# Perceiver: cross-attention, self-attention and expert layers over two batches

A Trainium2 kernel in Tile, and a series of changes to it. Each change is traced through the code, then its result is given.

The kernel runs a chain of cross-attention, self-attention and feed-forward layers on 256 latent tokens for each of two batches, with a context of 4096 rows per batch. Most projections split both operands into a high and a low part and take three matmuls in `mm3`, while weights arrive as 512-column tiles through `load_weight` (sync DMA into `raw`, then a split on ScalarE and GpSimd into `w`). `kv` projects the context's keys and values for the last cross-attention into DRAM, and `x3` walks eight steps, one per batch and group of four heads, in which `mh_apply` of one step is interleaved with `mh_shift` of the next; `then(b)` runs `a3` and `f3_attn` once a batch has its four groups. Every SBUF and PSUM tile belongs to a tag with a fixed number of slots, takes a slot at its first write in code order and gives it back after its last reader. Semaphores between engines are generated from these accesses, and `self.after` adds extra edges that hold a load or memset back until its stage.

## The kernel

This version passes the check below. Parts that the changes do not touch are left out, as marked.

~~~python
from contextlib import ExitStack
from functools import partial
import numpy as np
import concourse.bacc as bacc
import concourse.bass as bass
import concourse.tile as tile
from concourse import mybir
from concourse.bass_utils import run_bass_kernel_spmd
F32 = mybir.dt.float32
F32R = mybir.dt.float32r
BF16 = mybir.dt.bfloat16
U8 = mybir.dt.uint8
I32 = mybir.dt.int32
AF = mybir.ActivationFunctionType
ALU = mybir.AluOpType
AX = mybir.AxisListType
PSUM = bass.MemoryType.PSUM
DRAM = bass.MemoryType.DRAM
P = 128
B, S, D, L = 2, 256, 256, 4096
NTOK = B * S
NT = NTOK // P
QT = S // P
HEADS, HD = 16, 16
STRIP = 32
SLOT = 2048
BIG = 1.0e30
LEAST = -3.0e38
KEY_PARTS = (0, 1, 2, 0, 1, 0)
QUERY_PARTS = (0, 0, 0, 1, 1, 2)
STACK = 6 * HD
def rows128(m):
    r, n = m.shape
    return m.reshape(r // P, P, n).transpose(1, 0, 2)
def half_swapped(w):
    return np.roll(w.reshape(4, 2, 32, -1), 1, axis=1).reshape(w.shape)
def experts(w):
    return w.transpose(1, 0, 2).reshape(w.shape[1], -1)
def _slots():
    s = []
    def slot(*parts):
        s.append(parts)
    def cut(key, i):
        return lambda a: rows128(a[key].T)[:, :, i * 256 : (i + 1) * 256]
# ... lines 45 to 121 left out
SLOTS = _slots()
# ... lines 123 to 130 left out
PART_AT = _parts()
COLS = [
# ... lines 133 to 156 left out
ROWS = [
# ... lines 158 to 201 left out
def _places(sizes):
    at, places = 0, {}
    for name, n in sizes:
        places[name] = (at, n)
        at += n
    return places, at
COL_AT, NCOL = _places([(n, k) for n, k, _ in COLS])
ROW_AT, NROW = _places([(n, k) for n, k, _ in ROWS])
CONST_AT, NCONST = _places([(n, c.shape[1]) for n, c in _consts()])
def host_arrays(a):
# ... lines 212 to 222 left out
    return {
        "x": np.ascontiguousarray(a["x"].reshape(NTOK, D)),
        "ctx": np.ascontiguousarray(ctx),
        "ctxT": np.ascontiguousarray(ctx.T),
        "keep": np.ascontiguousarray(a["mask_BxS2_bk0"]),
        "drop": np.ascontiguousarray(a["mask_BxS2_ik0"]),
        "w": w,
        "cols": cols,
        "rows": np.concatenate([a[key].reshape(-1) for _, _, key in ROWS])[None, :],
        "consts": np.ascontiguousarray(np.concatenate([c for _, c in _consts()], axis=1)),
    }
def run(steps):
    for _ in steps:
        pass
class Pair:
    def __init__(self, h, l):
        self.h, self.l = h, l
    def __getitem__(self, k):
        return Pair(self.h[k], self.l[k])
    def rearrange(self, *a, **k):
        return Pair(self.h.rearrange(*a, **k), self.l.rearrange(*a, **k))
    def to_broadcast(self, shape):
        return Pair(self.h.to_broadcast(shape), self.l.to_broadcast(shape))
class Weight:
    def __init__(self, k, name):
        self.k, self.name = k, name
        self.slot, self.at, self.r, self.n = PART_AT[name]
        self.got = {}
    def __call__(self, c, lo=0, hi=None):
        a, b = c * self.n + lo, c * self.n + (self.n if hi is None else hi)
        i = a // 512
        assert (b - 1) // 512 == i
        if i not in self.got:
            self.got[i] = self.k.load_weight(self.slot, self.at + i * 512)
        return self.got[i][:, a - i * 512 : b - i * 512]
def f32(ap):
    return ap.bitcast(F32)
CLASSES = {
    "big": (4096, 12),
    "ctx": (4096, 4),
    "t4": (4096, 5),
    "pt": (4096, 2),
    "w": (4096, 11),
    "t2": (2176, 9),
    "raw": (2048, 3),
    "fill": (4096, 4),
    "fv": (2176, 3),
}
SIZE = {F32: 4, F32R: 4, BF16: 2, U8: 1, I32: 4}
class Perceiver:
    def __init__(self, ctx, tc, ins, out):
        self.tc, self.nc, self.ins, self.out = tc, tc.nc, ins, out
        self.n = 0
        pool = lambda name, **k: ctx.enter_context(tc.tile_pool(name=name, **k))
        self.pools = {c: pool(c, bufs=n) for c, (_, n) in CLASSES.items()}
        self.fix = pool("fix", bufs=1)
        self.xp = pool("x", bufs=2)
        self.rowp = pool("row", bufs=3)
        self.sm = pool("small", bufs=2)
        self.ps = {c: pool(f"ps_{c}", bufs=n, space=PSUM) for c, n in (("mm", 4), ("tp", 2), ("acc", 1), ("fill", 1))}
        self.dram = pool("dram", bufs=1, space=DRAM)
        self.flip, self.gate = 0, None
        self.wts = {}
    def t(self, pool, shape, tag, dt=F32, **k):
        self.n += 1
        return pool.tile(shape, dt, tag=tag, name=f"{tag}_{self.n}", **k)
    def tile(self, cls, shape, dt=F32):
        assert int(np.prod(shape[1:])) * SIZE[dt] <= CLASSES[cls][0], (cls, shape)
        return self.t(self.pools[cls], shape, cls, dt)
    def small(self, shape, tag, dt=F32, **k):
        return self.t(self.sm, shape, tag, dt, **k)
    def pair(self, cls, n=512):
        t = self.tile(cls, [P, 2, n], F32R)
        return Pair(t[:, 0, :], t[:, 1, :])
    def psum(self, cls="mm"):
        return self.t(self.ps[cls], [P, 512], cls)
    def psum2(self, cls="mm"):
        return self.psum(cls).rearrange("p (t d) -> p t d", t=2)
    def weight(self, name):
        if name not in self.wts:
            self.wts[name] = Weight(self, name)
        return self.wts[name]
    def load_weight(self, slot, at):
        raw = self.tile("raw", [P, 512])
        self.nc.sync.dma_start(raw, self.ins["w"][slot, :, at : at + 512])
        w = self.pair("w")
        self.split(w, raw)
        return w
    def col(self, name, i=0, n=1):
        at = COL_AT[name][0] + i
        return self.cols[:, at : at + n]
    def col_pair(self, name, i=0, n=1):
        at = COL_AT[name][0] + i
        return self.colp[:, at : at + n]
    def row(self, name, at=0, n=None):
        a, size = ROW_AT[name]
        n = n or size
        r = self.tile("t2", [P, n]) if n > 256 else self.t(self.rowp, [P, n], "row")
        load = self.nc.sync.dma_start(r, self.ins["rows"][0:1, a + at : a + at + n].to_broadcast([P, n]))
        if self.gate:
            self.after(load)
        return r
    def const(self, name, dst=None, at=0, n=None):
        a, size = CONST_AT[name]
        n = n or size
        c = self.t(self.fix, [P, n], f"c_{name}") if dst is None else dst
        load = self.nc.sync.dma_start(c, self.ins["consts"][:, a + at : a + at + n])
        if dst is not None:
            self.after(load)
        return c
    def after(self, inst, gate=None):
        gate = gate or self.gate
        self.tc.add_manual_dep(inst.ins, gate.ins.name, mybir.DependencyInfo(mybir.DependencyClass.Sync, mybir.DependencyReason.DATA), reason="not before its stage")
    def copy(self, out, in_):
        self.flip ^= 1
        if self.flip:
            self.nc.vector.tensor_copy(out, in_)
        else:
            self.nc.scalar.copy(out, in_)
    def split(self, dst, src, low=None):
        self.nc.scalar.copy(dst.h, src)
        (low or self.nc.gpsimd).tensor_tensor(dst.l, src, f32(dst.h), ALU.subtract)
    def split_v(self, dst, src):
        self.nc.vector.tensor_copy(dst.h, src)
        self.nc.gpsimd.tensor_tensor(dst.l, src, f32(dst.h), ALU.subtract)
    def split_ps(self, dst, ps, bias=None, scale=None):
        nc = self.nc
        if bias is not None:
# ... lines 351 to 358 left out
    def mm3(self, ps, a, b, start=True, stop=True, shared=False):
        mm = partial(self.nc.tensor.matmul, skip_group_check=shared)
        mm(ps, lhsT=a.h, rhs=b.h, start=start, stop=False)
        mm(ps, lhsT=a.h, rhs=b.l, start=False, stop=False)
        mm(ps, lhsT=a.l, rhs=b.h, start=False, stop=stop)
    def chain(self, ps, terms):
        for i, (a, b) in enumerate(terms):
            self.mm3(ps, a, b, i == 0, i == len(terms) - 1)
    def proj_t(self, ps, w, xT, m):
        self.chain(ps, [(w(c, m * P, (m + 1) * P), x) for c, x in enumerate(xT)])
    def proj(self, ps, xT, t, w, lo=0, hi=None):
        self.chain(ps, [(x[:, t * P : (t + 1) * P], w(c, lo, hi)) for c, x in enumerate(xT)])
    def proj_both(self, xT, w):
        ps = self.psum2()
        for t in range(QT):
            self.proj(ps[:, t, :], xT, t, w)
        return ps
    def power(self, out, in_, n):
        self.nc.gpsimd.tensor_tensor(out, in_, self.mhalf[:, :n], ALU.pow)
    def layernorm(self, x):
        nc = self.nc
        st = self.small([P, QT, 6], "bn_st")
        mv = self.small([P, QT, 2], "bn_mv")
        for i in range(QT):
            nc.vector.bn_stats(st[:, i, :], x[:, i, :])
            nc.vector.bn_aggr(mv[:, i, :], st[:, i, :])
        ve = self.small([P, QT], "bn_ve")
        nc.vector.tensor_scalar(ve, mv[:, :, 1], 1e-5, None, ALU.add)
        rs = self.small([P, QT], "bn_rs")
        self.power(rs, ve, QT)
        xn = self.tile("t2", [P, QT, D])
        for i in range(QT):
            self.gate = nc.vector.tensor_scalar(xn[:, i, :], x[:, i, :], mv[:, i, 0:1], rs[:, i : i + 1], ALU.subtract, ALU.mult)
        return xn
    def transposed(self, x, n=2, cls="t4", scale=None, bias=None):
        nc = self.nc
        out = []
        for c0 in range(0, n, 2):
            ps = self.psum2()
            for c in range(2):
                for i in range(QT):
                    nc.tensor.transpose(ps[:, c, i * P : (i + 1) * P], x[i][:, (c0 + c) * P : (c0 + c + 1) * P], self.eye)
            xT = self.pair(cls).rearrange("p (c n) -> p c n", c=2)
            if scale is None:
                self.split_ps(xT, ps)
            elif bias is None:
                for c in range(2):
                    self.split_ps(xT[:, c, :], ps[:, c, :], scale=self.col(scale, c0 + c))
            else:
                u = self.tile("t2", [P, 2, S])
                for c in range(2):
                    nc.vector.tensor_scalar(u[:, c, :], ps[:, c, :], self.col(scale, c0 + c), self.col(bias, c0 + c), ALU.mult, ALU.add)
                self.split(xT, u)
            out += [xT[:, 0, :], xT[:, 1, :]]
        return out
    @staticmethod
    def tiles(x):
        return [x[:, t, :] for t in range(QT)]
    def normed_t(self, x):
        return self.transposed(self.tiles(self.layernorm(x)))
    def proj_t_all(self, w, xT, bias=None, scale=None):
        out = self.pair("t4").rearrange("p (c n) -> p c n", c=2)
        ps = self.psum2()
# ... lines 422 to 428 left out
    @staticmethod
    def both(r):
        return r.unsqueeze(1).to_broadcast([P, 2, r.shape[1]])
    def new_x(self, b):
        return self.t(self.xp, [P, QT, D], f"x{b}")
    def add_row(self, x, row):
        xb = self.tile("t2", [P, QT, D])
        self.nc.gpsimd.tensor_tensor(xb, x, self.both(row), ALU.add)
        return xb
    def context_t(self, at):
        out = []
        for c in range(2):
            raw = self.tile("raw", [P, 512])
# ... lines 442 to 445 left out
    def x_queries(self, b, pre, scale):
# ... lines 447 to 452 left out
        qrow = self.tile("t2", [1, S])
# ... lines 454 to 460 left out
    def x_scores(self, b, queries, masked=False):
# ... lines 462 to 465 left out
        for k in range(8):
            at = b * L + k * 512
            cT = self.context_t(at)
            if masked:
                gone = self.tile("t2", [P, 512], U8)
                nc.sync.dma_start(gone, self.ins["keep"][b : b + 1, k * 512 : (k + 1) * 512].to_broadcast([P, 512]))
                nc.vector.tensor_scalar(gone, gone, 0.0, None, ALU.is_equal)
            if k % 2 == 0:
                s.append([self.tile("big", [P, 2, 512]) for q in range(QT)])
# ... lines 475 to 498 left out
    def x_values(self, b, s):
        nc = self.nc
        acc = self.psum2("acc")
        for k in range(0, L // P, 2):
            at = b * L + k * P
            raw = self.tile("raw", [P, 2, D])
# ... lines 505 to 519 left out
        return [oT[:, 0, :], oT[:, 1, :]]
    def scaled_plus(self, b, ps, ri, xb):
        y = self.new_x(b)
        for t in range(QT):
            self.nc.vector.scalar_tensor_tensor(y[:, t, :], ps[:, t, :], ri[:, t : t + 1], xb[:, t, :], ALU.mult, ALU.add)
        self.x[b] = y
    def x_plain_out(self, b, pre, oT, ri):
        xb = self.add_row(self.x[b], self.row(f"{pre}.bv"))
        self.scaled_plus(b, self.proj_both(oT, self.weight(f"{pre}.wv")), ri, xb)
    def x0_bias(self):
        ps = self.psum()
        self.chain(ps[:, :D], [(self.col_pair("x0.bv", c).to_broadcast([P, P]), self.weight("x0.wo")(c)) for c in range(2)])
        bo = self.t(self.fix, [P, D], "x0_bo")
        self.nc.vector.tensor_add(bo, ps[:, :D], self.row("x0.bo"))
        self.bo = bo
    def x0_out(self, b, oT, ri):
        xb = self.add_row(self.x[b], self.bo)
        cT = self.proj_t_all(self.weight("x0.wv"), oT)
        self.scaled_plus(b, self.proj_both(cT, self.weight("x0.wo")), ri, xb)
    def rmsnorm_t(self, x, scale):
        nc = self.nc
        ss = self.small([P, QT], "ss")
        xr = self.tile("t2", [P, QT, D])
# ... lines 543 to 549 left out
    def a0(self, b):
# ... lines 551 to 560 left out
        sq = self.tile("t2", [P, 2, S])
        nc.scalar.activation(sq, ps, AF.Square)
        qT = self.tile("t2", [P, 2, S])
        nc.scalar.activation(qT, sq, AF.Exp, scale=-0.5)
        kx = self.tile("t2", [P, QT, D])
        v = self.tile("t2", [P, QT, 2, P])
        for i in range(QT):
            ps = self.psum()
            self.proj(ps, xrT, i, wkv)
            sq = self.tile("t2", [P, 256])
# ... lines 571 to 573 left out
        kv = self.tile("t2", [P, 2, 256])
# ... lines 575 to 584 left out
        o = self.tile("t2", [P, QT, D])
# ... lines 586 to 601 left out
        y = self.tile("t2", [P, QT, D])
        u = self.tile("t2", [P, QT, D])
# ... lines 604 to 608 left out
        for m in range(4):
# ... lines 610 to 613 left out
            g = self.tile("t2", [P, S])
# ... lines 615 to 617 left out
        base = self.tile("t2", [P, QT, D])
        nc.gpsimd.tensor_tensor(base, x, y, ALU.add)
        ps = self.proj_both(hT, conv2)
        u = self.tile("t2", [P, QT, D])
# ... lines 622 to 625 left out
    def f0_in(self, b, h):
# ... lines 627 to 629 left out
        for m in range(8):
# ... lines 631 to 633 left out
            g = self.tile("t2", [P, 2, S])
# ... lines 635 to 639 left out
    def f0_mid(self, h, name, classes):
        nc = self.nc
        out = []
        for i in range(4):
# ... lines 644 to 648 left out
            for m in range(2):
                g = self.tile("t2", [P, NTOK])
# ... lines 651 to 655 left out
    def f0_out(self, b, h):
        nc = self.nc
        ps = self.proj_both([x[:, b * S : (b + 1) * S] for x in h], self.weight("f0.w3"))
        u = self.tile("t2", [P, QT, D])
# ... lines 660 to 663 left out
    def a1(self, b):
# ... lines 665 to 672 left out
        base = self.tile("t2", [P, QT, D])
# ... lines 674 to 679 left out
        p = self.tile("t2", [P, QT, S])
# ... lines 681 to 690 left out
        u = self.tile("t2", [P, QT, D])
# ... lines 692 to 695 left out
    def logits(self, xT, gate, bias=None):
# ... lines 697 to 699 left out
        lgT = self.tile("t2", [8, S])
# ... lines 701 to 711 left out
    def wide(v):
        return v.unsqueeze(2).to_broadcast([P, v.shape[1], 8])
# ... lines 714 to 725 left out
    def without(self, v, hot):
        out = self.small([P, v.shape[1], 8], "without")
        self.nc.vector.scalar_tensor_tensor(
            out.rearrange("p t e -> p (t e)"), hot.rearrange("p t e -> p (t e)"), -BIG, v.rearrange("p t e -> p (t e)"), ALU.mult, ALU.add
        )
        return out
    def f1_gates(self, b):
        nc = self.nc
        xnT = self.normed_t(self.x[b])
        top, hot = self.first_max(self.logits(xnT, "f1.gate"), "a")
        rw = self.small([P, QT], "rw")
        nc.scalar.activation(rw, top, AF.Sigmoid)
        g8 = self.small([P, QT, 8], "g8")
        nc.vector.tensor_mul(g8, hot, self.wide(rw))
        return xnT, g8
    def f1_up(self, xnT, g8):
        nc = self.nc
        wg, wu = self.weight("f1.wg"), self.weight("f1.wu")
        hs = [self.tile("big", [P, 8 * P]) for t in range(QT)]
        for q in range(2):
            for t in range(QT):
                psg, psu = self.psum(), self.psum()
                self.proj(psg, xnT, t, wg, q * 512, (q + 1) * 512)
                self.proj(psu, xnT, t, wu, q * 512, (q + 1) * 512)
                g = self.tile("t2", [P, 512])
                for j in range(4):
                    e, s = 4 * q + j, slice(j * P, (j + 1) * P)
                    ge = g8[:, t, e : e + 1]
                    nc.scalar.activation(g[:, s], psg[:, s], AF.Silu, scale=ge)
                    nc.vector.scalar_tensor_tensor(hs[t][:, e * P : (e + 1) * P], psu[:, s], ge, g[:, s], ALU.mult, ALU.mult)
        return hs
    def down(self, b, hT, weights):
        ps = self.psum2()
        for t in range(QT):
            self.chain(ps[:, t, :], [(x[:, t * P : (t + 1) * P], w) for x, w in zip(hT, weights)])
        y = self.new_x(b)
        self.nc.vector.tensor_add(y, ps, self.x[b])
        self.x[b] = y
    def f1_down(self, b, hs):
        wd = self.weight("f1.wd")
        self.down(b, self.transposed(hs, 8, "big"), [wd(e) for e in range(8)])
    def thirds(self, parts, v, tmp):
        nc = self.nc
        nc.scalar.copy(parts[0], v)
        nc.vector.tensor_tensor(tmp, v, parts[0], ALU.subtract)
        nc.vector.tensor_copy(parts[1], tmp)
        nc.vector.tensor_tensor(parts[2], tmp, parts[1], ALU.subtract)
    def parts_out(self, v, tag):
        parts = self.tile("t4", [P, 3, 2, S], BF16)
        self.thirds([parts[:, i, :, :] for i in range(3)], v, self.tile("t2", [P, 2, S]))
        dst = self.t(self.dram, [3, D, S], tag, BF16)
        self.nc.sync.dma_start(dst.rearrange("i (m p) t -> p i m t", p=P), parts)
        return dst
    def stack(self, rows, cls):
        halves = [self.tile(cls, [rows, HEADS // 2, S], BF16) for i in range(2)]
        for x in halves:
            self.after(self.nc.gpsimd.memset(x[STACK:rows, :, :], 1.0))
        return halves
    def fill(self, halves, src, order):
        for n, x in enumerate(halves):
            for i, c in enumerate(order):
                part = src[c, n * P : (n + 1) * P, :].rearrange("(h r) t -> r h t", r=HD)
                self.nc.sync.dma_start(x[i * HD : (i + 1) * HD, :, :], part)
    @staticmethod
    def head(halves):
        return lambda h: halves[h // 8][:, h % 8, :]
    def mh_queries(self, w, xT, bias, tag, cls):
        nc = self.nc
        ps = self.psum2()
        q = self.tile("t2", [P, 2, S])
        for m in range(2):
            self.proj_t(ps[:, m, :], w, xT, m)
            nc.vector.tensor_scalar(q[:, m, :], ps[:, m, :], self.col(bias, m), 0.25, ALU.add, ALU.mult)
        src = self.parts_out(q, tag)
        qs = self.stack(STACK + 4, cls)
        for x in qs:
            nc.gpsimd.memset(x[STACK : STACK + 3, :, :], 0.0)
        self.fill(qs, src, QUERY_PARTS)
        return qs
    def mh_shift(self, qs, g, keys, rows, nk, tags=("tp",)):
        nc = self.nc
        w = min(nk, 512)
        pm = self.small([P, 4, QT, nk // w], f"pm{nk}", bufs=2)
        query = self.head(qs)
        turn = 0
        for k in range(nk // w):
            for j in range(4):
                ps = None
                for t in range(QT):
                    if ps is None or w == 512:
                        ps = self.psum(tags[turn % len(tags)])
                        turn += 1
                    out = ps if w == 512 else ps[:, t * w : (t + 1) * w]
                    nc.tensor.matmul(out, lhsT=query(4 * g + j)[:rows, t * P : (t + 1) * P], rhs=keys(j, k * w, w), start=True, stop=True)
                    if w == 512:
                        nc.vector.reduce_max(pm[:, j, t, k : k + 1], ps, axis=AX.X)
                if w < 512:
                    nc.vector.reduce_max(pm[:, j, :, k], ps.rearrange("p (t n) -> p t n", t=QT), axis=AX.X)
            yield
        nm = self.small([P, 4 * QT], "mh_nm", bufs=2)
        nc.vector.tensor_reduce(nm, pm.rearrange("p j t k -> p (j t) k"), axis=AX.X, op=ALU.max, negate=True)
        parts = self.small([P, 3, 4 * QT], "mh_parts", BF16, bufs=2)
        tmp = self.small([P, 4 * QT], "mh_tmp", bufs=2)
        nc.vector.tensor_copy(parts[:, 0, :], nm)
        nc.vector.tensor_tensor(tmp, nm, parts[:, 0, :], ALU.subtract)
        nc.vector.tensor_copy(parts[:, 1, :], tmp)
        nc.vector.tensor_tensor(parts[:, 2, :], tmp, parts[:, 1, :], ALU.subtract)
        for jj in range(2):
            ps = self.psum("tp")
            for i in range(4):
                nc.tensor.matmul(ps[STACK : STACK + 3, i * P : (i + 1) * P], lhsT=parts[:, :, 4 * jj + i], rhs=self.eyeb, start=True, stop=True)
            h = 4 * g + 2 * jj
            self.copy(qs[h // 8][STACK : STACK + 3, h % 8 : h % 8 + 2, :], ps[STACK : STACK + 3, :].rearrange("p (j n) -> p j n", j=2))
    def mh_apply(self, qs, g, keys, rows, nk, v, o, cls, scale=1.0, acc="acc"):
        nc = self.nc
        acc = self.psum(acc)
        n = nk // P
        query = self.head(qs)
        for k in range(n):
            p = self.tile(cls, [P, 4, S])
            for hp in range(2):
                ps = self.psum2()
                for jj in range(2):
                    j = 2 * hp + jj
                    nc.tensor.matmul(ps[:, jj, :], lhsT=keys(j, k * P, P), rhs=query(4 * g + j)[:rows, :], start=True, stop=True)
                self.mark = nc.scalar.activation(p[:, 2 * hp : 2 * hp + 2, :], ps, AF.Exp, scale=scale)
            for j in range(4):
                nc.tensor.matmul(
                    acc[STRIP * j : STRIP * j + HD + 1, :S],
                    lhsT=v(k, j),
                    rhs=p[:, j, :],
                    start=k == 0,
                    stop=k == n - 1,
                )
            yield
        self.ot_turn ^= 1
        oT = self.ots[self.ot_turn]
        for j in range(4):
            self.copy(oT[STRIP * j : STRIP * j + HD + 1, :], acc[STRIP * j : STRIP * j + HD + 1, :S])
        ps = self.psum("tp")
        for t in range(QT):
            nc.tensor.transpose(ps[:, t * P : (t + 1) * P], oT[:, t * P : (t + 1) * P], self.eye)
        ps4 = ps[:, :S].rearrange("p (t j r) -> p t j r", t=QT, j=4)
        ri = self.small([P, QT, 4], "mh_ri")
        nc.vector.reciprocal(ri, ps4[:, :, :, HD])
        nc.vector.tensor_mul(
            o[:, :, g * 64 : (g + 1) * 64].rearrange("p t (j d) -> p t j d", j=4),
            ps4[:, :, :, :HD],
            ri.unsqueeze(3).to_broadcast([P, QT, 4, HD]),
        )
    def a2_merged(self):
        nc = self.nc
        wk, wv = self.weight("a2.wkT"), self.weight("a2.wv")
        u = self.tile("t2", [P, 2, P])
# ... lines 880 to 885 left out
    def a2(self, b):
# ... lines 887 to 893 left out
        q = self.tile("t2", [P, 2, S])
        nc.vector.tensor_copy(q, ps)
        sq = self.tile("t2", [P, 2, S])
# ... lines 897 to 901 left out
        norm = self.tile("t2", [HEADS, 2, S])
        nc.vector.tensor_copy(norm[:, 0, :], ps[:HEADS, :S])
        parts = self.tile("t2", [HEADS, 3, S], BF16)
# ... lines 905 to 913 left out
        v = self.tile("t2", [P, QT, HEADS, HD + 1])
# ... lines 915 to 918 left out
        o = self.tile("t2", [P, QT, D])
# ... lines 920 to 932 left out
    def f2_gates(self, b):
        nc = self.nc
        xnT = self.normed_t(self.x[b])
        lg = self.logits(xnT, "f2.gate", bias=self.row("f2.br"))
        v1, hot1 = self.first_max(lg, "a")
        v2, hot2 = self.first_max(self.without(lg, hot1), "b")
# ... lines 939 to 941 left out
        g1 = self.small([P, QT], "g1")
        nc.vector.tensor_scalar(g1, d, 1.0, None, ALU.add)
        nc.vector.reciprocal(g1, g1)
        g2 = self.small([P, QT], "g2")
# ... lines 946 to 948 left out
        h2 = self.small([P, QT, 8], "gh")
        nc.vector.tensor_mul(h2, hot2, self.wide(g2))
        nc.vector.tensor_add(g8, g8, h2)
        return xnT, g8
    def f2_up(self, xnT, g8):
        nc = self.nc
        w1, w3, s13 = self.weight("f2.w1"), self.weight("f2.w3"), self.weight("f2.s13")
        hs = [self.tile("big", [P, 8 * P]) for t in range(QT)]
        shared = self.tile("t2", [P, QT, 2 * P])
        for q in range(2):
            for t in range(QT):
                psg, psu = self.psum(), self.psum()
                self.proj(psg, xnT, t, w1, q * 512, (q + 1) * 512)
                self.proj(psu, xnT, t, w3, q * 512, (q + 1) * 512)
                g = self.tile("t2", [P, 512])
                nc.scalar.activation(g, psg, AF.Silu)
                for j in range(4):
                    e, s = 4 * q + j, slice(j * P, (j + 1) * P)
                    nc.vector.scalar_tensor_tensor(hs[t][:, e * P : (e + 1) * P], psu[:, s], g8[:, t, e : e + 1], g[:, s], ALU.mult, ALU.mult)
        for t in range(QT):
            ps = self.psum()
            self.proj(ps, xnT, t, s13)
            g = self.tile("t2", [P, 256])
            nc.scalar.activation(g, ps[:, :256], AF.Silu)
            nc.vector.tensor_mul(shared[:, t, :], ps[:, 256:], g)
        return hs, shared
    def f2_down(self, b, hs, shared):
        w2, s2 = self.weight("f2.w2"), self.weight("f2.s2")
        hT = self.transposed(hs, 8, "big") + self.transposed(self.tiles(shared), 2, "big")
        self.down(b, hT, [w2(e) for e in range(8)] + [s2(e) for e in range(2)])
    def kv_setup(self):
        nc = self.nc
        self.kd = [self.t(self.dram, [3, D, L], f"kd{b}", BF16) for b in range(B)]
        self.vd = [self.t(self.dram, [4, P, L // P, 4 * (HD + 1)], f"vd{b}") for b in range(B)]
        mi = self.tile("t2", [B * L // P, P], I32)
        nc.sync.dma_start(mi, self.ins["drop"].rearrange("b (k p) -> (b k) p", p=P))
        mf = self.tile("t2", [B * L // P, 4, P], BF16)
        nc.gpsimd.memset(mf, 1.0)
        nc.vector.tensor_scalar(mf[:, 3, :], mi, 0.0, -BIG, ALU.is_gt, ALU.mult)
        self.md = self.t(self.dram, [4, B, L], "md", BF16)
        nc.sync.dma_start(self.md.rearrange("r b (k p) -> (b k) r p", p=P), mf)
    def kv(self):
        nc = self.nc
        wk, wv = (self.weight(f"x3.{n}") for n in ("wk", "wv"))
        before = last = None
        for n in range(B * L // 256):
            b, at = n // (L // 256), n % (L // 256) * 256
            raw = self.tile("fv", [P, 2, 256])
            load = nc.sync.dma_start(raw, self.ins["ctxT"][:, n * 256 : (n + 1) * 256].rearrange("(c p) n -> p c n", p=P))
            if before is not None:
                self.after(load, before)
            cT = self.pair("fill").rearrange("p (c n) -> p c n", c=2)
            nc.vector.tensor_copy(cT.h, raw)
            nc.gpsimd.tensor_tensor(cT.l, raw, f32(cT.h), ALU.subtract)
            ps = self.psum2("fill")
            for m in range(2):
                self.chain(ps[:, m, :], [(wk(c, m * P, (m + 1) * P), cT[:, c, :]) for c in range(2)])
            part = self.tile("fill", [P, 2, 3, 256], BF16)
            tmp = self.tile("fv", [P, 2, 256])
            for m in range(2):
                bias = self.col("x3.bk", m)
                before = nc.scalar.activation(part[:, m, 0, :], ps[:, m, :], AF.Identity, bias=bias)
                nc.vector.scalar_tensor_tensor(tmp[:, m, :], ps[:, m, :], bias, part[:, m, 0, :], ALU.add, ALU.subtract)
            nc.vector.tensor_copy(part[:, :, 1, :], tmp)
            nc.gpsimd.tensor_tensor(part[:, :, 2, :], tmp, part[:, :, 1, :], ALU.subtract)
            for m in range(2):
                nc.sync.dma_start(self.kd[b].rearrange("i d n -> d i n")[m * P : (m + 1) * P, :, at : at + 256], part[:, m, :, :])
            ps = self.psum2("fill")
            for k in range(2):
                self.chain(ps[:, k, :], [(cT[:, c, k * P : (k + 1) * P], wv(c)) for c in range(2)])
            v = self.tile("fv", [P, 4, 2, 4, HD + 1])
            ones = nc.gpsimd.memset(v[:, :, :, :, HD], 1.0)
            if last is not None:
                self.after(ones, last)
            for k in range(2):
                last = nc.scalar.copy(v[:, :, k, :, :HD], ps[:, k, :].rearrange("p (g j d) -> p g j d", g=4, d=HD))
            nc.sync.dma_start(
                self.vd[b][:, :, at // P : at // P + 2, :].rearrange("g p k e -> p g k e"),
                v.rearrange("p g k j d -> p g k (j d)"),
            )
    def x3_keys(self, b, g, gate=None):
        nc = self.nc
        n = L // 4
        ks = [[self.tile("big", [STACK + 4, 2, n], BF16) for jj in range(2)] for i in range(4)]
        for i in range(4):
            cols = slice(i * n, (i + 1) * n)
            for jj in range(2):
                h, k = 4 * g + 2 * jj, ks[i][jj]
                for r, c in enumerate(KEY_PARTS):
                    part = self.kd[b][c, h * HD : (h + 2) * HD, cols].rearrange("(h r) n -> r h n", r=HD)
                    load = nc.sync.dma_start(k[r * HD : (r + 1) * HD, :, :], part)
                    if gate is not None:
                        self.after(load, gate)
                more = self.md[:, b, cols].unsqueeze(1).to_broadcast([4, 2, n])
                load = nc.sync.dma_start(k[STACK:, :, :], more)
                if gate is not None:
                    self.after(load, gate)
        return lambda j, at, w: ks[at // n][j // 2][:, j % 2, at % n : at % n + w]
    def x3_values(self, b, g, gate):
        vs = []
        for i in range(4):
            vs.append(self.tile("t2", [P, 8, 4, HD + 1]))
            self.after(self.nc.sync.dma_start(vs[i].rearrange("p k j d -> p k (j d)"), self.vd[b][g, :, 8 * i : 8 * i + 8, :]), gate)
        return lambda k, j: vs[k // 8][:, k % 8, j, :]
    def x3(self, then):
        nc = self.nc
        rows = STACK + 4
        bv = self.row("x3.bv")
        steps = [(b, g) for b in range(B) for g in range(4)]
        qs, xb, o, keys, vals = {}, {}, {}, {}, {}
        def ready(i):
            b, g = steps[i]
            if g == 0:
                xnT = self.normed_t(self.x[b])
                xb[b] = self.add_row(self.x[b], bv)
                qs[b] = self.mh_queries(self.weight("x3.wq"), xnT, "x3.bq", f"qd3{b}", "t4")
                o[b] = self.tile("t2", [P, QT, D])
            gate = self.gate if i == 0 else self.mark if i > 1 else None
            keys[i] = self.x3_keys(b, g, self.gate if i == 0 else None)
            vals[i] = self.x3_values(b, g, self.gate if i == 0 else self.mark)
            return self.mh_shift(qs[b], g, keys[i], rows, L)
        run(ready(0))
        for i, (b, g) in enumerate(steps):
            apply = self.mh_apply(qs[b], g, keys.pop(i), rows, L, vals.pop(i), o[b], "ctx")
            next(apply)
            shift = ready(i + 1) if i + 1 < len(steps) else iter(())
            for k, _ in enumerate(apply):
                if k % 4 == 1:
                    next(shift, None)
            run(shift)
            if g == 3:
                y = self.new_x(b)
                nc.gpsimd.tensor_tensor(y, o[b], xb[b], ALU.add)
                self.x[b] = y
                then(b)
    def a3(self, b):
        nc = self.nc
        ws = {f"a3.{n}": Weight(self, f"a3.{n}") for n in ("wq", "wqs", "wk", "wks", "wv", "wg", "wo")}
        gn = self.row("a3.gn")
        gw = gn.unsqueeze(1).to_broadcast([P, 4, P])
        xnT = self.normed_t(self.x[b])
        turn = self.const("turn", self.tile("t2", [P, 2 * S])).rearrange("p (i n) -> p i n", i=2)
        qT = self.tile("t2", [P, 2, S])
        kT = self.tile("t4", [P, 2, 2, S])
        self.after(nc.gpsimd.memset(kT[64:, 0, :, :], 0.0))
        self.after(nc.gpsimd.memset(kT[:64, 1, :, :], 0.0))
        for i, n in enumerate("qk"):
            ps = [self.psum2(), self.psum2()]
            for j, w in enumerate((f"a3.w{n}", f"a3.w{n}s")):
                for m in range(2):
                    self.proj_t(ps[j][:, m, :], ws[w], xnT, m)
            u, w = self.tile("t2", [P, 2, S]), self.tile("t2", [P, 2, S])
            nc.vector.tensor_mul(u, ps[0], self.both(turn[:, 0, :]))
            nc.vector.tensor_mul(w, ps[1], self.both(turn[:, 1, :]))
            if i == 0:
                nc.gpsimd.tensor_tensor(qT, u, w, ALU.add)
            else:
                nc.gpsimd.tensor_tensor(kT[:64, 0, :, :], u[:64], w[:64], ALU.add)
                nc.vector.tensor_tensor(kT[64:, 1, :, :], u[64:], w[64:], ALU.add)
        v, gg = self.tile("fill", [P, QT, 512]), self.tile("fill", [P, QT, 512])
        for i in range(QT):
            ps = self.psum()
            self.proj(ps, xnT, i, ws["a3.wv"])
            nc.vector.tensor_copy(v[:, i, :], ps)
            ps = self.psum()
            self.proj(ps, xnT, i, ws["a3.wg"])
            nc.scalar.activation(gg[:, i, :], ps, AF.Silu)
            g4 = gg[:, i, :].rearrange("p (h n) -> p h n", h=4)
            nc.gpsimd.tensor_tensor(g4, g4, gw, ALU.mult)
        on = self.tile("fill", [P, QT, 512])
        aT = []
        for h in range(4):
            decay = self.const("decay", self.tile("t2", [P, 512]), 512 * h, 512).rearrange("p (t n) -> p t n", t=2)
            c = h // 2
            ps = self.psum2()
            for t in range(QT):
                nc.tensor.matmul(ps[:, t, :], lhsT=kT[:, h % 2, c, t * P : (t + 1) * P], rhs=qT[:, c, :], start=True, stop=True)
            aT.append(self.tile("t2", [P, 2, S]))
            nc.vector.tensor_mul(aT[h], ps, decay)
        for t in range(QT):
# ... lines 1129 to 1132 left out
            sq = self.tile("t2", [P, 4, P])
            nc.scalar.activation(sq, ps, AF.Square)
            ss = self.small([P, 4], "ss3")
            nc.vector.reduce_sum(ss, sq, axis=AX.X)
            nc.vector.tensor_scalar(ss, ss, 1.0 / P, 1e-5, ALU.mult, ALU.add)
            rs = self.small([P, 4], "rs3")
            self.power(rs, ss, 4)
            u = self.tile("t2", [P, 4, P])
            nc.vector.tensor_mul(u, ps, rs.unsqueeze(2).to_broadcast([P, 4, P]))
            nc.gpsimd.tensor_tensor(on[:, t, :], u.rearrange("p h n -> p (h n)"), gg[:, t, :], ALU.mult)
        onT = self.transposed(self.tiles(on), 4)
        y = self.new_x(b)
        nc.vector.tensor_add(y, self.proj_both(onT, ws["a3.wo"]), self.x[b])
        self.x[b] = y
    def f3_attn(self, b):
        nc = self.nc
        rows = STACK + 3
        wk, wv, wo = (Weight(self, f"f3.{n}") for n in ("wk", "wv", "wo"))
        xn = self.layernorm(self.x[b])
        hT = self.transposed(self.tiles(self.layernorm(xn)), scale="f3.g1", bias="f3.c1")
        qs = self.mh_queries(Weight(self, "f3.wq"), hT, "f3.bq", f"qdf{b}", "fill")
        kk = self.tile("t2", [P, 2, S])
        ps = self.psum2()
        for m in range(2):
            self.proj_t(ps[:, m, :], wk, hT, m)
            nc.vector.tensor_scalar(kk[:, m, :], ps[:, m, :], self.col("f3.bk", m), None, ALU.add)
        src = self.parts_out(kk, f"kdf{b}")
        ks = self.stack(rows, "fill")
        self.fill(ks, src, KEY_PARTS)
        bv = self.row("f3.bv").rearrange("p (h d) -> p h d", d=HD)
        v = self.tile("t2", [P, QT, HEADS, HD + 1])
        self.after(nc.gpsimd.memset(v[:, :, :, HD], 1.0))
        ps = self.proj_both(hT, wv)
        for t in range(QT):
            nc.vector.tensor_add(v[:, t, :, :HD], ps[:, t, :].rearrange("p (h d) -> p h d", d=HD), bv)
        o = self.tile("t2", [P, QT, D])
        key = self.head(ks)
        for g in range(4):
            keys = lambda j, at, n, g=g: key(4 * g + j)[:, at : at + n]
            run(self.mh_shift(qs, g, keys, rows, S))
        for g in range(4):
            keys = lambda j, at, n, g=g: key(4 * g + j)[:, at : at + n]
            run(self.mh_apply(qs, g, keys, rows, S, lambda k, j: v[:, k, 4 * g + j, :], o, "ctx", acc="fill"))
        xb = self.add_row(xn, self.row("f3.bo"))
        oT = self.transposed(self.tiles(o))
        y = self.tile("t2", [P, QT, D])
        nc.vector.tensor_add(y, self.proj_both(oT, wo), xb)
        base = self.new_x(b)
        nc.gpsimd.tensor_tensor(base, self.x[b], y, ALU.add)
        h2 = self.layernorm(y)
        nc.vector.tensor_mul(h2, h2, self.both(self.row("f3.g2")))
        nc.gpsimd.tensor_tensor(h2, h2, self.both(self.row("f3.c2")), ALU.add)
        return h2, base
    def moe(self, h2s, base):
        nc = self.nc
        cap = P
        lg = self.small([P, NT, 8], "r_lg", bufs=1)
        for b in range(B):
            hT = self.transposed(self.tiles(h2s[b]))
            nc.vector.tensor_copy(lg[:, 2 * b : 2 * b + 2, :], self.logits(hT, "f3.gate"))
        sm = lambda tag, n=8: self.small([P, NT, n] if n > 1 else [P, NT], tag, bufs=1)
        mx = sm("r_mx", 1)
        nc.vector.reduce_max(mx, lg, axis=AX.X)
# ... lines 1196 to 1247 left out
        for i in range(NT):
            pm.append(self.tile("ctx", [P, 8, cap], F32R))
            gm = self.tile("t4", [P, 8, cap])
# ... lines 1251 to 1270 left out
        for e in range(8):
# ... lines 1272 to 1274 left out
            for half in range(2):
# ... lines 1276 to 1278 left out
                h = self.tile("t2", [P, 512])
# ... lines 1280 to 1289 left out
            u = self.tile("t2", [P, D])
# ... lines 1291 to 1297 left out
        for b in range(B):
# ... lines 1299 to 1302 left out
            o = self.tile("t2", [P, QT, D])
            nc.vector.tensor_add(o, ps, base[b])
            nc.sync.dma_start(self.out[b * S : (b + 1) * S, :].rearrange("(t p) d -> p t d", p=P), o)
    def setup(self):
# ... lines 1307 to 1332 left out
        for x in self.ots:
            nc.gpsimd.memset(x, 0.0)
    def x_layer(self, pre, scale, masked, out, then, between=None):
        q = [self.x_queries(b, pre, scale) for b in range(B)]
        s = [self.x_scores(b, q[b], masked) for b in range(B)]
        p = []
        for b in range(B):
            e, ri = self.x_exp(s[b])
            oT = self.x_values(b, e)
            out(b, oT, ri)
            if b == 0:
                then(0)
    def run(self):
        self.setup()
        self.kv_setup()
        self.x_layer("x0", 1.0 / 16.0, True, self.x0_out_first, self.a0)
        self.a0(1)
        h = []
        for b in range(B):
            self.f0_in(b, h)
        h = self.f0_mid(h, "h1", ("big", "ctx"))
        h = self.f0_mid(h, "h2", ("big", "big"))
        for b in range(B):
            self.f0_out(b, h)
        self.x_layer("x1", 1.0, False, lambda b, o, r: self.x_plain_out(b, "x1", o, r), self.a1)
        self.a1(1)
        g = [self.f1_gates(b) for b in range(B)]
        hs = [self.f1_up(*g[b]) for b in range(B)]
        for b in range(B):
            self.f1_down(b, hs[b])
        self.x_layer("x2", 4.0, False, lambda b, o, r: self.x_plain_out(b, "x2", o, r), lambda b: (self.a2_merged(), self.a2(b)))
        self.a2(1)
        g = [self.f2_gates(b) for b in range(B)]
        hs = [self.f2_up(*g[b]) for b in range(B)]
        for b in range(B):
            self.f2_down(b, *hs[b])
        self.kv()
        f = []
        def then(b):
            self.a3(b)
            f.append(self.f3_attn(b))
        self.x3(then)
        self.moe([x for x, _ in f], [x for _, x in f])
    def x0_out_first(self, b, oT, ri):
        if b == 0:
            self.x0_bias()
        self.x0_out(b, oT, ri)
def kernel(**inputs):
    arrays = host_arrays({k: np.asarray(v) for k, v in inputs.items()})
    nc = bacc.Bacc("TRN2", target_bir_lowering=False, num_devices=1)
    ins = {n: nc.dram_tensor(f"in_{n}", a.shape, mybir.dt.from_np(a.dtype), kind="ExternalInput").ap() for n, a in arrays.items()}
    out = nc.dram_tensor("out", (NTOK, D), F32, kind="ExternalOutput").ap()
# ... lines 1385 to 1389 left out
~~~

## The check

Each version is built for the chip and then run in the instruction-level simulator with its race detector on. The run must end, and the outputs must be finite and agree with the reference within bounds. A version can fail by a data race (a PSUM bank conflict among them), a semaphore race, a deadlock, NaN or inf, wrong values, a read of memory that it has not written, or a refusal by the build. The simulator fills memory that was never written with NaN and refuses most reads of bytes that still belong to an earlier tile. Tile gives a tile its slot at its first write; tiles of one tag take their slots in the order in which the code first writes them, while other ready work may be reordered; a deadlock over slots is found when the kernel is built.

## Change 1, to the kernel above

This one passes the check and is taken as given; some later changes start from it.

~~~diff
--- before.py
+++ after.py
@@ -244,8 +244,8 @@
     def to_broadcast(self, shape):
         return Pair(self.h.to_broadcast(shape), self.l.to_broadcast(shape))
 class Weight:
-    def __init__(self, k, name):
-        self.k, self.name = k, name
+    def __init__(self, k, name, cls="w"):
+        self.k, self.cls = k, cls
         self.slot, self.at, self.r, self.n = PART_AT[name]
         self.got = {}
     def __call__(self, c, lo=0, hi=None):
@@ -253,7 +253,7 @@
         i = a // 512
         assert (b - 1) // 512 == i
         if i not in self.got:
-            self.got[i] = self.k.load_weight(self.slot, self.at + i * 512)
+            self.got[i] = self.k.load_weight(self.slot, self.at + i * 512, self.cls)
         return self.got[i][:, a - i * 512 : b - i * 512]
 def f32(ap):
     return ap.bitcast(F32)
@@ -262,11 +262,11 @@
     "ctx": (4096, 4),
     "t4": (4096, 5),
     "pt": (4096, 2),
-    "w": (4096, 11),
-    "t2": (2176, 9),
+    "w": (4096, 9),
+    "t2": (2176, 8),
     "raw": (2048, 3),
-    "fill": (4096, 4),
-    "fv": (2176, 3),
+    "fill": (4096, 6),
+    "fv": (2176, 4),
 }
 SIZE = {F32: 4, F32R: 4, BF16: 2, U8: 1, I32: 4}
 class Perceiver:
@@ -279,7 +279,7 @@
         self.xp = pool("x", bufs=2)
         self.rowp = pool("row", bufs=3)
         self.sm = pool("small", bufs=2)
-        self.ps = {c: pool(f"ps_{c}", bufs=n, space=PSUM) for c, n in (("mm", 4), ("tp", 2), ("acc", 1), ("fill", 1))}
+        self.ps = {c: pool(f"ps_{c}", bufs=n, space=PSUM) for c, n in (("mm", 3), ("tp", 3), ("acc", 1), ("fill", 1))}
         self.dram = pool("dram", bufs=1, space=DRAM)
         self.flip, self.gate = 0, None
         self.wts = {}
@@ -302,10 +302,10 @@
         if name not in self.wts:
             self.wts[name] = Weight(self, name)
         return self.wts[name]
-    def load_weight(self, slot, at):
+    def load_weight(self, slot, at, cls):
         raw = self.tile("raw", [P, 512])
         self.nc.sync.dma_start(raw, self.ins["w"][slot, :, at : at + 512])
-        w = self.pair("w")
+        w = self.pair(cls)
         self.split(w, raw)
         return w
     def col(self, name, i=0, n=1):
@@ -740,7 +740,7 @@
         return xnT, g8
     def f1_up(self, xnT, g8):
         nc = self.nc
-        wg, wu = self.weight("f1.wg"), self.weight("f1.wu")
+        wg, wu = Weight(self, "f1.wg"), Weight(self, "f1.wu")
         hs = [self.tile("big", [P, 8 * P]) for t in range(QT)]
         for q in range(2):
             for t in range(QT):
@@ -762,7 +762,7 @@
         self.nc.vector.tensor_add(y, ps, self.x[b])
         self.x[b] = y
     def f1_down(self, b, hs):
-        wd = self.weight("f1.wd")
+        wd = Weight(self, "f1.wd")
         self.down(b, self.transposed(hs, 8, "big"), [wd(e) for e in range(8)])
     def thirds(self, parts, v, tmp):
         nc = self.nc
@@ -952,7 +952,7 @@
         return xnT, g8
     def f2_up(self, xnT, g8):
         nc = self.nc
-        w1, w3, s13 = self.weight("f2.w1"), self.weight("f2.w3"), self.weight("f2.s13")
+        w1, w3, s13 = Weight(self, "f2.w1"), Weight(self, "f2.w3"), Weight(self, "f2.s13")
         hs = [self.tile("big", [P, 8 * P]) for t in range(QT)]
         shared = self.tile("t2", [P, QT, 2 * P])
         for q in range(2):
@@ -973,11 +973,14 @@
             nc.vector.tensor_mul(shared[:, t, :], ps[:, 256:], g)
         return hs, shared
     def f2_down(self, b, hs, shared):
-        w2, s2 = self.weight("f2.w2"), self.weight("f2.s2")
+        w2, s2 = Weight(self, "f2.w2"), Weight(self, "f2.s2")
         hT = self.transposed(hs, 8, "big") + self.transposed(self.tiles(shared), 2, "big")
         self.down(b, hT, [w2(e) for e in range(8)] + [s2(e) for e in range(2)])
     def kv_setup(self):
         nc = self.nc
+        self.kv_w = [Weight(self, f"x3.{n}", "fill") for n in ("wk", "wv")]
+        for w in self.kv_w:
+            w(0)
         self.kd = [self.t(self.dram, [3, D, L], f"kd{b}", BF16) for b in range(B)]
         self.vd = [self.t(self.dram, [4, P, L // P, 4 * (HD + 1)], f"vd{b}") for b in range(B)]
         mi = self.tile("t2", [B * L // P, P], I32)
@@ -989,7 +992,7 @@
         nc.sync.dma_start(self.md.rearrange("r b (k p) -> (b k) r p", p=P), mf)
     def kv(self):
         nc = self.nc
-        wk, wv = (self.weight(f"x3.{n}") for n in ("wk", "wv"))
+        wk, wv = self.kv_w
         before = last = None
         for n in range(B * L // 256):
             b, at = n // (L // 256), n % (L // 256) * 256
@@ -1047,7 +1050,7 @@
     def x3_values(self, b, g, gate):
         vs = []
         for i in range(4):
-            vs.append(self.tile("t2", [P, 8, 4, HD + 1]))
+            vs.append(self.tile("fv", [P, 8, 4, HD + 1]))
             self.after(self.nc.sync.dma_start(vs[i].rearrange("p k j d -> p k (j d)"), self.vd[b][g, :, 8 * i : 8 * i + 8, :]), gate)
         return lambda k, j: vs[k // 8][:, k % 8, j, :]
     def x3(self, then):
@@ -1055,15 +1058,13 @@
         rows = STACK + 4
         bv = self.row("x3.bv")
         steps = [(b, g) for b in range(B) for g in range(4)]
-        qs, xb, o, keys, vals = {}, {}, {}, {}, {}
+        qs, o, keys, vals = {}, {}, {}, {}
         def ready(i):
             b, g = steps[i]
             if g == 0:
                 xnT = self.normed_t(self.x[b])
-                xb[b] = self.add_row(self.x[b], bv)
                 qs[b] = self.mh_queries(self.weight("x3.wq"), xnT, "x3.bq", f"qd3{b}", "t4")
-                o[b] = self.tile("t2", [P, QT, D])
-            gate = self.gate if i == 0 else self.mark if i > 1 else None
+                o[b] = self.new_x(b)
             keys[i] = self.x3_keys(b, g, self.gate if i == 0 else None)
             vals[i] = self.x3_values(b, g, self.gate if i == 0 else self.mark)
             return self.mh_shift(qs[b], g, keys[i], rows, L)
@@ -1077,9 +1078,9 @@
                     next(shift, None)
             run(shift)
             if g == 3:
-                y = self.new_x(b)
-                nc.gpsimd.tensor_tensor(y, o[b], xb[b], ALU.add)
-                self.x[b] = y
+                nc.gpsimd.tensor_tensor(o[b], o[b], self.both(bv), ALU.add)
+                nc.vector.tensor_add(o[b], o[b], self.x[b])
+                self.x[b] = o[b]
                 then(b)
     def a3(self, b):
         nc = self.nc
~~~

## Change 2, to the kernel above

~~~diff
--- before.py
+++ after.py
@@ -1096,7 +1096,7 @@
             ps = [self.psum2(), self.psum2()]
             for j, w in enumerate((f"a3.w{n}", f"a3.w{n}s")):
                 for m in range(2):
-                    self.proj_t(ps[j][:, m, :], ws[w], xnT, m)
+                    self.proj_t(ps[j][:, m, :], self.weight(w), xnT, m)
             u, w = self.tile("t2", [P, 2, S]), self.tile("t2", [P, 2, S])
             nc.vector.tensor_mul(u, ps[0], self.both(turn[:, 0, :]))
             nc.vector.tensor_mul(w, ps[1], self.both(turn[:, 1, :]))
@@ -1105,13 +1105,13 @@
             else:
                 nc.gpsimd.tensor_tensor(kT[:64, 0, :, :], u[:64], w[:64], ALU.add)
                 nc.vector.tensor_tensor(kT[64:, 1, :, :], u[64:], w[64:], ALU.add)
-        v, gg = self.tile("fill", [P, QT, 512]), self.tile("fill", [P, QT, 512])
+        v, gg = self.tile("big", [P, QT, 512]), self.tile("big", [P, QT, 512])
         for i in range(QT):
             ps = self.psum()
-            self.proj(ps, xnT, i, ws["a3.wv"])
+            self.proj(ps, xnT, i, self.weight("a3.wv"))
             nc.vector.tensor_copy(v[:, i, :], ps)
             ps = self.psum()
-            self.proj(ps, xnT, i, ws["a3.wg"])
+            self.proj(ps, xnT, i, self.weight("a3.wg"))
             nc.scalar.activation(gg[:, i, :], ps, AF.Silu)
             g4 = gg[:, i, :].rearrange("p (h n) -> p h n", h=4)
             nc.gpsimd.tensor_tensor(g4, g4, gw, ALU.mult)
~~~

The change makes `a3` fetch its query, key, value and gate weights through the cache `self.weight`, and allocates `v` and `gg` from `big` instead of `fill`. Two things are to be checked: whether the `w` slots hold the tiles kept between the two `a3` calls together with every other weight loaded meanwhile, and whether `v` and `gg` get `big` slots alongside the `x3_keys` tiles without a circular wait.

The four query and key weights are 256 columns wide over two chunks, one 512-column tile each. `a3.wv` and `a3.wg` fill a 512-wide `ps`, two tiles each. So 8 of 11 `w` slots stay taken from the first `a3` to the second. `x3.wq` has its last reader in `ready(4)`, before the first `then`. Three slots remain for two tiles of `ws["a3.wo"]`, then one each of `f3.wq`, `f3.wk`, `f3.wv` and `f3.wo`. `a3.wo` needs its two at once, the others one. They enter in that order, and no projection needs a later tile to finish, so three slots pass them all.

Each step's `x3_keys` writes eight `big` tiles of twelve. After `ready(4)` come `v` and `gg`, which take slots that step 3's `mh_apply` frees: 8 + 2 = 10. Step 5's keys follow, two at once and six waiting. `v` and `gg` are local to `a3`, which reads no step 5 keys, and step 4's `mh_apply` reads only its own. Both free slots without step 5, so no wait closes.

Verdict: it passes the check.

Result: the version passed the check.

## Change 3, on top of change 1

~~~diff
--- before.py
+++ after.py
@@ -952,7 +952,7 @@
         return xnT, g8
     def f2_up(self, xnT, g8):
         nc = self.nc
-        w1, w3, s13 = Weight(self, "f2.w1"), Weight(self, "f2.w3"), Weight(self, "f2.s13")
+        w1, w3, s13 = self.weight("f2.w1"), self.weight("f2.w3"), self.weight("f2.s13")
         hs = [self.tile("big", [P, 8 * P]) for t in range(QT)]
         shared = self.tile("t2", [P, QT, 2 * P])
         for q in range(2):
~~~

The change makes `f2_up` fetch `f2.w1`, `f2.w3` and `f2.s13` through the cache `self.weight`, so both calls share the loaded tiles. Two things are to be checked: whether all `w` tiles kept from the first `f2_up` call to the second fit the nine slots, and whether the second call can reach its last reads of them with three `mm` PSUM slots.

`f2.w1` and `f2.w3` are read over two chunks and two values of `q`, four tiles each. `f2.s13` fills all 512 columns of `ps` over two chunks, two tiles. Cached, all 10 have readers in the second `f2_up`, and `w` has 9 slots. The eight tiles and the first of `s13` take them, and the second `s13` tile waits. The earliest release is an `f2.w1` tile, last read by the second call's `psg` chain at `q` = 0, `t` = 1.

In the first call's last loop, `ps` of `t` = 0 and of `t` = 1 have each begun with the first `s13` tile and wait for the second: two of three `mm` slots. The second call's first `psg` takes the third, so `psu` has none. That `psg` is freed by `nc.scalar.activation(g, psg, AF.Silu)`, but its `g` comes after the first call's two `g` tiles in the order of `t2`, and those need the unfinished `ps` tiles.

So `psg` of `t` = 1 never starts, the `f2.w1` tile is never freed, and the second `s13` tile never loads. The circle is closed.

Verdict: it deadlocks.

Result: the version deadlocked.

~~~text
DeadlockException: Deadlock detected!
Tile w_1680_8072 (needed by I-8073, InstTensorCopy from kernel.py::343) is waiting for a slot of tag 'w' of pool 'w' (bufs=9); all of that tag's slots are held by w_1651_7948, w_1653_7953, w_1655_7964, w_1657_7969, w_1665_8008, w_1667_8013, w_1669_8024, w_1671_8029, w_1678_8067.
Tile raw_1717_8247 (needed by I-8248, InstDMACopy from kernel.py::307) is waiting for a slot of tag 'raw' of pool 'raw' (bufs=3); all of that tag's slots are held by raw_1679_8070, raw_1713_8237, raw_1715_8242.
Tile mm_1688_8098 (needed by I-8105, InstMatmult from kernel.py::361) is waiting for a slot of tag 'mm' of pool 'ps_mm' (bufs=3); all of that tag's slots are held by mm_1676_8064, mm_1682_8084, mm_1687_8097.
[cut]
~~~

## Change 4, to the kernel above

~~~diff
--- before.py
+++ after.py
@@ -1142,15 +1142,15 @@
             nc.gpsimd.tensor_tensor(on[:, t, :], u.rearrange("p h n -> p (h n)"), gg[:, t, :], ALU.mult)
         onT = self.transposed(self.tiles(on), 4)
         y = self.new_x(b)
-        nc.vector.tensor_add(y, self.proj_both(onT, ws["a3.wo"]), self.x[b])
+        nc.vector.tensor_add(y, self.proj_both(onT, self.weight("a3.wo")), self.x[b])
         self.x[b] = y
     def f3_attn(self, b):
         nc = self.nc
         rows = STACK + 3
-        wk, wv, wo = (Weight(self, f"f3.{n}") for n in ("wk", "wv", "wo"))
+        wk, wv, wo = (self.weight(f"f3.{n}") for n in ("wk", "wv", "wo"))
         xn = self.layernorm(self.x[b])
         hT = self.transposed(self.tiles(self.layernorm(xn)), scale="f3.g1", bias="f3.c1")
-        qs = self.mh_queries(Weight(self, "f3.wq"), hT, "f3.bq", f"qdf{b}", "fill")
+        qs = self.mh_queries(self.weight("f3.wq"), hT, "f3.bq", f"qdf{b}", "big")
         kk = self.tile("t2", [P, 2, S])
         ps = self.psum2()
         for m in range(2):
~~~

The change fetches `a3.wo` and the four `f3_attn` weights through the cache `self.weight`, and allocates the `f3_attn` query stacks from `big` instead of `fill`. Two things are to be checked: whether the `w` slots left beside the cached tiles suffice for the second `a3` call's own weights, and whether the query stacks get `big` slots beside the `x3_keys` tiles without a circular wait.

`a3.wo` has four 256-wide chunks, two tiles. `f3.wq`, `f3.wk`, `f3.wv` and `f3.wo` have two chunks, one tile each. Six of 11 `w` slots are thus kept for the second `then`, leaving five. `ws` still names `a3.wo`, but a `Weight` loads only when called, so that entry takes nothing. The second `a3` loads `wq`, `wqs`, `wk` and `wks` one by one, each finished after its two `proj_t` calls. In `for i in range(QT)` two tiles of `a3.wv` and two of `a3.wg` are live together in code order. Four fit in five slots.

A query stack is 8·256·2 = 4096 bytes, and there are two. They follow the eight tiles of step 4's keys in the order of `big`, and step 3's `mh_apply` frees slots for them: 8 + 2 = 10 of 12. Step 5's keys get two slots, and six tiles wait. The stacks' readers lie in `f3_attn`, which reads no keys of `x3` and accumulates in PSUM `fill`. Step 4's `mh_apply` reads its own keys only. None of these reads needs step 5, so the stacks and step 4's keys release.

Verdict: it passes the check.

Result: the version passed the check.

## Change 5, on top of change 1

~~~diff
--- before.py
+++ after.py
@@ -740,7 +740,7 @@
         return xnT, g8
     def f1_up(self, xnT, g8):
         nc = self.nc
-        wg, wu = Weight(self, "f1.wg"), Weight(self, "f1.wu")
+        wg, wu = self.weight("f1.wg"), self.weight("f1.wu")
         hs = [self.tile("big", [P, 8 * P]) for t in range(QT)]
         for q in range(2):
             for t in range(QT):
@@ -762,7 +762,7 @@
         self.nc.vector.tensor_add(y, ps, self.x[b])
         self.x[b] = y
     def f1_down(self, b, hs):
-        wd = Weight(self, "f1.wd")
+        wd = self.weight("f1.wd")
         self.down(b, self.transposed(hs, 8, "big"), [wd(e) for e in range(8)])
     def thirds(self, parts, v, tmp):
         nc = self.nc
@@ -952,7 +952,7 @@
         return xnT, g8
     def f2_up(self, xnT, g8):
         nc = self.nc
-        w1, w3, s13 = Weight(self, "f2.w1"), Weight(self, "f2.w3"), Weight(self, "f2.s13")
+        w1, w3, s13 = self.weight("f2.w1"), self.weight("f2.w3"), self.weight("f2.s13")
         hs = [self.tile("big", [P, 8 * P]) for t in range(QT)]
         shared = self.tile("t2", [P, QT, 2 * P])
         for q in range(2):
~~~

The change makes `f1_up`, `f1_down` and `f2_up` fetch their weights through the cache `self.weight`, so the calls for both batches share the loaded tiles. Two things are to be checked: whether the `f1` tiles in `w` are released in time for the loads that follow them, and whether the `f2.w1`, `f2.w3` and `f2.s13` tiles kept across both `f2_up` calls fit the nine slots.

`f1.wg` and `f1.wu` take two chunks times two values of `q`, eight tiles in nine `w` slots. The second `f1_up` reads them for the last time. `wd(e)` is 256 wide for eight `e`, four tiles, first written for `f1_down(0)`. The second `f1_up` reads none of them, so it frees slots freely, and `f1_down(1)` then frees the four. This place holds.

`f2.w1` and `f2.w3` have four tiles each, and `f2.s13`, 512 wide over two chunks, has two. All 10 are kept for the second `f2_up`, against nine slots, so the second `s13` tile waits. The first release needs the second call's `psg` chain at `q` = 0, `t` = 1.

The first call's two `ps` tiles of the `s13` loop have begun and wait for that tile, holding two of three `mm` slots. The second call's first `psg` holds the third, leaving none for `psu`. Its Silu writes a `g` that follows the two blocked `g` tiles in the order of `t2`, so `psg` stays. The `psg` of `t` = 1 never starts, and no `w` slot comes free.

Verdict: it deadlocks.

Result: the version deadlocked.

~~~text
DeadlockException: Deadlock detected!
Tile w_1656_8012 (needed by I-8013, InstTensorCopy from kernel.py::343) is waiting for a slot of tag 'w' of pool 'w' (bufs=9); all of that tag's slots are held by w_1627_7888, w_1629_7893, w_1631_7904, w_1633_7909, w_1641_7948, w_1643_7953, w_1645_7964, w_1647_7969, w_1654_8007.
Tile raw_1693_8187 (needed by I-8188, InstDMACopy from kernel.py::307) is waiting for a slot of tag 'raw' of pool 'raw' (bufs=3); all of that tag's slots are held by raw_1655_8010, raw_1689_8177, raw_1691_8182.
Tile mm_1664_8038 (needed by I-8045, InstMatmult from kernel.py::361) is waiting for a slot of tag 'mm' of pool 'ps_mm' (bufs=3); all of that tag's slots are held by mm_1652_8004, mm_1658_8024, mm_1663_8037.
[cut]
~~~

## Change 6, on top of change 2

~~~diff
--- before.py
+++ after.py
@@ -836,9 +836,9 @@
                 nc.tensor.matmul(ps[STACK : STACK + 3, i * P : (i + 1) * P], lhsT=parts[:, :, 4 * jj + i], rhs=self.eyeb, start=True, stop=True)
             h = 4 * g + 2 * jj
             self.copy(qs[h // 8][STACK : STACK + 3, h % 8 : h % 8 + 2, :], ps[STACK : STACK + 3, :].rearrange("p (j n) -> p j n", j=2))
-    def mh_apply(self, qs, g, keys, rows, nk, v, o, cls, scale=1.0, acc="acc"):
-        nc = self.nc
-        acc = self.psum(acc)
+    def mh_apply(self, qs, g, keys, rows, nk, v, o, cls, scale=1.0):
+        nc = self.nc
+        acc = self.psum("acc")
         n = nk // P
         query = self.head(qs)
         for k in range(n):
@@ -1066,7 +1066,7 @@
             gate = self.gate if i == 0 else self.mark if i > 1 else None
             keys[i] = self.x3_keys(b, g, self.gate if i == 0 else None)
             vals[i] = self.x3_values(b, g, self.gate if i == 0 else self.mark)
-            return self.mh_shift(qs[b], g, keys[i], rows, L)
+            return self.mh_shift(qs[b], g, keys[i], rows, L, ("tp", "tp", "fill"))
         run(ready(0))
         for i, (b, g) in enumerate(steps):
             apply = self.mh_apply(qs[b], g, keys.pop(i), rows, L, vals.pop(i), o[b], "ctx")
@@ -1083,7 +1083,6 @@
                 then(b)
     def a3(self, b):
         nc = self.nc
-        ws = {f"a3.{n}": Weight(self, f"a3.{n}") for n in ("wq", "wqs", "wk", "wks", "wv", "wg", "wo")}
         gn = self.row("a3.gn")
         gw = gn.unsqueeze(1).to_broadcast([P, 4, P])
         xnT = self.normed_t(self.x[b])
@@ -1115,7 +1114,7 @@
             nc.scalar.activation(gg[:, i, :], ps, AF.Silu)
             g4 = gg[:, i, :].rearrange("p (h n) -> p h n", h=4)
             nc.gpsimd.tensor_tensor(g4, g4, gw, ALU.mult)
-        on = self.tile("fill", [P, QT, 512])
+        on = self.tile("big", [P, QT, 512])
         aT = []
         for h in range(4):
             decay = self.const("decay", self.tile("t2", [P, 512]), 512 * h, 512).rearrange("p (t n) -> p t n", t=2)
@@ -1142,22 +1141,22 @@
             nc.gpsimd.tensor_tensor(on[:, t, :], u.rearrange("p h n -> p (h n)"), gg[:, t, :], ALU.mult)
         onT = self.transposed(self.tiles(on), 4)
         y = self.new_x(b)
-        nc.vector.tensor_add(y, self.proj_both(onT, ws["a3.wo"]), self.x[b])
+        nc.vector.tensor_add(y, self.proj_both(onT, self.weight("a3.wo")), self.x[b])
         self.x[b] = y
     def f3_attn(self, b):
         nc = self.nc
         rows = STACK + 3
-        wk, wv, wo = (Weight(self, f"f3.{n}") for n in ("wk", "wv", "wo"))
+        wk, wv, wo = (self.weight(f"f3.{n}") for n in ("wk", "wv", "wo"))
         xn = self.layernorm(self.x[b])
         hT = self.transposed(self.tiles(self.layernorm(xn)), scale="f3.g1", bias="f3.c1")
-        qs = self.mh_queries(Weight(self, "f3.wq"), hT, "f3.bq", f"qdf{b}", "fill")
+        qs = self.mh_queries(self.weight("f3.wq"), hT, "f3.bq", f"qdf{b}", "big")
         kk = self.tile("t2", [P, 2, S])
         ps = self.psum2()
         for m in range(2):
             self.proj_t(ps[:, m, :], wk, hT, m)
             nc.vector.tensor_scalar(kk[:, m, :], ps[:, m, :], self.col("f3.bk", m), None, ALU.add)
         src = self.parts_out(kk, f"kdf{b}")
-        ks = self.stack(rows, "fill")
+        ks = self.stack(rows, "big")
         self.fill(ks, src, KEY_PARTS)
         bv = self.row("f3.bv").rearrange("p (h d) -> p h d", d=HD)
         v = self.tile("t2", [P, QT, HEADS, HD + 1])
@@ -1172,7 +1171,7 @@
             run(self.mh_shift(qs, g, keys, rows, S))
         for g in range(4):
             keys = lambda j, at, n, g=g: key(4 * g + j)[:, at : at + n]
-            run(self.mh_apply(qs, g, keys, rows, S, lambda k, j: v[:, k, 4 * g + j, :], o, "ctx", acc="fill"))
+            run(self.mh_apply(qs, g, keys, rows, S, lambda k, j: v[:, k, 4 * g + j, :], o, "ctx"))
         xb = self.add_row(xn, self.row("f3.bo"))
         oT = self.transposed(self.tiles(o))
         y = self.tile("t2", [P, QT, D])
~~~

The change caches the remaining `a3` and `f3_attn` weights, moves `on` and the query and key stacks to `big`, puts every `mh_apply` accumulator in `acc`, and lets `x3`'s `mh_shift` use `fill` PSUM. Two things are to be checked: whether the `acc` slot passes between `x3` and `f3_attn` without a circular wait, and whether all weights kept between the two `then` calls fit the `w` slots.

`acc` has one slot. Step 3's accumulator ends with the `self.copy` calls into `oT`, then the code writes four accumulators in `f3_attn(0)`, one after another, and step 4's at the `next(apply)` after `then(0)`. Each is freed by its own `mh_apply`, so the slot alone closes no circle. It does place step 4's behind those of `f3_attn(0)`, as the `p` tiles in `ctx` do.

Kept in `w` for the second `then` are `wq`, `wqs`, `wk`, `wks` (one tile each), two each of `a3.wv`, `a3.wg` and `a3.wo`, and four of `f3`: 14 tiles for 11 slots. In code order 4 + 4 + 2 tiles of `a3` and `f3.wq` fill all eleven. `f3.wk` waits.

Any of the eleven is freed only by readers in `a3(1)` or `f3_attn(1)`, which need `self.x[1]` after step 7. Step 7 needs step 4's `mh_apply`, which stands behind `f3_attn(0)`'s. That one reads `ks`, filled from `kk`, which `proj_t` computes with `f3.wk`. The wait returns to its start.

Verdict: it deadlocks.

Result: the version deadlocked.

~~~text
DeadlockException: Deadlock detected!
Tile w_2878_13486 (needed by I-13487, InstTensorCopy from kernel.py::343) is waiting for a slot of tag 'w' of pool 'w' (bufs=11); all of that tag's slots are held by w_2793_13147, w_2795_13164, w_2801_13188, w_2803_13205, w_2810_13231, w_2812_13236, w_2815_13249, w_2817_13254, w_2850_13365, w_2852_13370, w_2869_13439.
Tile raw_3873_17491 (needed by I-17492, InstDMACopy from kernel.py::307) is waiting for a slot of tag 'raw' of pool 'raw' (bufs=3); all of that tag's slots are held by raw_2877_13484, raw_2887_13532, raw_2972_13862.
[cut]
~~~
